# A change to a kernel

A Trainium2 kernel in raw Bass for eight cores. Each change is traced through the code before it is run; then its result is given, and at the end why.

## The inputs

The reference program's inputs, by name, type and shape, before any split over the cores:

~~~text
x: float32 [8, 112, 512]
ctx_2048: float32 [8, 375, 512]
mask_Bx1xSxS2_ff0: float32 [8, 1, 112, 375]
L0_xattn_ln1_scale: float32 [512]
L0_xattn_ln1_offset: float32 [512]
L0_xattn_wq1: float32 [512, 2048]
L0_xattn_bq1: float32 [2048]
L0_xattn_wk1: float32 [512, 2048]
L0_xattn_bk1: float32 [2048]
L0_xattn_wv1: float32 [512, 2048]
L0_xattn_bv1: float32 [2048]
L0_xattn_wo1: float32 [2048, 512]
L0_xattn_bo1: float32 [512]
L0_xattn_bias_k1: float32 [1, 1, 16, 128]
L0_xattn_bias_v1: float32 [1, 1, 16, 128]
L0_xattn_ln2_scale: float32 [512]
L0_xattn_ln2_offset: float32 [512]
L0_xattn_wq2: float32 [512, 2048]
L0_xattn_bq2: float32 [2048]
L0_xattn_wk2: float32 [512, 2048]
L0_xattn_bk2: float32 [2048]
L0_xattn_wv2: float32 [512, 2048]
L0_xattn_bv2: float32 [2048]
L0_xattn_wo2: float32 [2048, 512]
L0_xattn_bo2: float32 [512]
L0_xattn_bias_k2: float32 [1, 1, 16, 128]
L0_xattn_bias_v2: float32 [1, 1, 16, 128]
L0_xattn_ln_mlp_scale: float32 [512]
L0_xattn_ln_mlp_offset: float32 [512]
L0_xattn_w_fc1: float32 [512, 2048]
L0_xattn_b_fc1: float32 [2048]
L0_xattn_w_fc2: float32 [2048, 512]
L0_xattn_b_fc2: float32 [512]
L1_xattn_Wq: float32 [512, 512]
L1_xattn_bq: float32 [512]
L1_xattn_Wk: float32 [512, 128]
L1_xattn_bk: float32 [128]
L1_xattn_Wv: float32 [512, 128]
L1_xattn_bv: float32 [128]
L1_xattn_Wo: float32 [512, 512]
L1_xattn_bo: float32 [512]
L1_xattn_gamma: float32 [512]
L1_xattn_beta: float32 [512]
~~~

## The kernel

This version passes the check below. Parts that the changes do not touch are left out, as marked.

~~~python
from contextlib import ExitStack
import numpy as np
import concourse.bass as bass
from concourse import mybir
from concourse.alu_op_type import AluOpType as ALU
F32 = mybir.dt.float32
F32R = mybir.dt.float32r
ACT = mybir.ActivationFunctionType
AX = mybir.AxisListType
CORES = 8
P = 128
S, D = 112, 512
T = 375
T1 = T + 1
C = D // P
LAYERS = 2
H, HD = 16, 128
HG = 4
G = H // HG
GROUPS = LAYERS * G
TILES = [(0, 128), (128, 128), (256, T1 - 256)]
NT = len(TILES)
F = 2048
MG = F // D
KV, HS = 8, 16
J = 4
PAIRS = KV // 2
ORDER = [2 * p + a for a in range(2) for p in range(PAIRS)]
PICK = HS + PAIRS * P
PW = NT * P
# ... lines 31 to 33 left out
LN_STEPS = 6
PASSES = ((0, 0), (0, 1), (1, 0))
RAW = 3
KT = 6
PR = 4
PS = 3
TB = 4
P_BK, P_BV, P_BIASK = (i * LAYERS * H for i in range(3))
P_NORM = 3 * LAYERS * H
# ... lines 43 to 45 left out
P_ALL = P_BV1 + 1
BODY_BLOCKS = [
# ... lines 48 to 56 left out
FIRST_BLOCKS = [("K", 0), ("Q", 0), ("V", 0), ("K", 1)]
LAST_BLOCKS = [("A", 2), ("A", 3), ("B", 0), ("B", 1), ("B", 2), ("B", 3), ("LQ", 0), ("LO", 0)]
BLOCKS = FIRST_BLOCKS + sum(BODY_BLOCKS, []) + LAST_BLOCKS
BLOCK = {name: b for b, name in enumerate(BLOCKS)}
SLOT = {"K": 0, "Q": 1, "O": 2, "V": 3}
LAST_SLOT = {("K1", 0): 0, ("A", 0): 1, ("A", 1): 3, ("A", 2): 2, ("A", 3): 0, ("B", 0): 1, ("B", 1): 3, ("B", 2): 2, ("B", 3): 0,
             ("LQ", 0): 1, ("LO", 0): 3}
POOL_BLOCKS = [name for name in BLOCKS if name in (("V", 0), ("A", 2), ("B", 1), ("LQ", 0), ("LO", 0)) or name[0] == "O"
               or name[0] == "Q" and name[1] % G]
DVE_BLOCKS = [name for name in BLOCKS if name not in POOL_BLOCKS]
PT_TILES = 16
PT_ACT = [(k, t) for k in range(KV) for t in range(NT) if t == 0 or t == 2 and k % 4 == 3]
PT_DVE = [(k, t) for k in range(KV) for t in range(NT) if (k, t) not in PT_ACT]
def pt_tile(k, t):
    n = NT * k + t
    return n if n < PT_TILES else (n - PT_TILES) % J * NT + (n - PT_TILES) // J
def pt_free(k, t):
    return max(0, (NT * k + t - PT_TILES) // J + 1)
def low_count(name, chunk):
    if name in POOL_BLOCKS:
        return "w_lo_pool", 4 * POOL_BLOCKS.index(name) + chunk + 1
    return "w_lo", 4 * DVE_BLOCKS.index(name) + chunk + 1
def slot_of(name):
    return LAST_SLOT.get(name, SLOT.get(name[0]))
# ... lines 81 to 96 left out
NUMBER = {name: n for n, name in enumerate(projections())}
# ... lines 98 to 112 left out
def loads(b):
    return 16 * (b // RAW + (1 if b % RAW else 0))
def build(nc, x_d, ctx_d, mask_d, w_d, wv_d, par_d, pick_d, rows_d, qrow_d, vrow_d, gb_d, out_d):
    st = ExitStack()
    with st:
        def sb(name, shape, dt=F32):
            return st.enter_context(nc.sbuf_tensor(name, shape, dt))
        def sem(name):
            return st.enter_context(nc.semaphore(name))
        def f32(ap):
            return ap.bitcast(F32)
        def after(eng, s, count):
            if count > 0:
                eng.wait_ge(s, count)
        bank = [st.enter_context(nc.psum_tensor(f"bank{i}", [P, 512], F32)) for i in range(8)]
# ... lines 128 to 164 left out
        rz = sb("rz", [S, PR])
        zsum1 = sb("zsum1", [S, J, KV])
        p_sb = p_all[0:S, :].rearrange("p (s t) -> p s t", s=PS * J)
# ... lines 168 to 211 left out
        def wait_low(eng, name, chunk=3):
            s, count = low_count(name, chunk)
            eng.wait_ge(by_name[s], count)
        def weight_parts(name, chunk):
            b, cols = BLOCK[name], slice(chunk * D, (chunk + 1) * D)
            return w_split[:, slot_of(name), 0, cols], w_split[:, slot_of(name), 1, cols], w_raw[:, b % RAW, cols]
        def weights(name, lo):
            return w_split[:, slot_of(name), lo, :].rearrange("p (c n) -> p c n", c=4)
# ... lines 220 to 231 left out
            def load_query_row(w):
                if w:
                    sp.wait_ge(proj_out, NUMBER["Q", w - 1, 0] + 1)
                sp.dma_start(q_row[:, :], qrow_d[w:w + 1, :].partition_broadcast(S)).then_inc(q_row_loaded, 16)
            def load(b):
                for w in range(GROUPS):
                    if b == BLOCK[BODY_BLOCKS[w][0]] + RAW:
                        load_query_row(w + 1)
                wait_low(sp, BLOCKS[b - RAW])
                sp.dma_start(w_raw[:, b % RAW, :], w_d[b]).then_inc(w_loaded[b % RAW], 16)
# ... lines 242 to 260 left out
        def _(pool):
# ... lines 262 to 273 left out
            def key_columns(w):
                for h in range(HG):
                    n = HG * w + h
                    after(pool, s_mm, n - KT + 1)
                    pool.tensor_copy(kT_s[:, n % KT, :, 0:1], f32(kbias_s[:, :, n:n + 1])).then_inc(k_col, 1)
            def inverse_root(times):
                pool.wait_ge(ln_step, LN_STEPS * times + 3)
                pool.tensor_tensor(rstd[:, 1:2], rstd[:, 0:1], rstd[:, 3:4], ALU.pow).then_inc(root, 1)
            def add_bias_row(i):
                if i == 0:
                    pool.wait_ge(rows_loaded, 16)
                if i < 3:
                    pool.wait_ge(hn_out, i + 1)
                else:
                    pool.wait_ge(ht_mm, 5)
                pool.tensor_tensor(x_sb[:, :], x_sb[:, :], bo[:, i, :], ALU.add).then_inc(bo_add, 1)
            def value_row(w):
                pool.wait_ge(proj_out, NUMBER["V", w, 0] + 1)
                pool.dma_start(f32(v_s[0:1, :, 0, :]), f32(vbias_s[w:w + 1, :, :])).then_inc(v_row, 16)
            def split(name):
                for c in range(4):
                    hi, lo, full = weight_parts(name, c)
                    pool.wait_ge(w_hi, 4 * BLOCK[name] + c + 1)
                    pool.tensor_tensor(lo, full, f32(hi), ALU.subtract).then_inc(w_lo_pool, 1)
# ... lines 298 to 306 left out
            pool.wait_ge(pool_step, 4)
            pool.memset(p_sb[:, 0:PR, T1:PW], 0.0).then_inc(pads, 1)
            add_bias_row(0)
            for w in range(GROUPS):
# ... lines 311 to 314 left out
                if w == 0:
                    pool.wait_ge(wv_hi, 1)
                    pool.wait_ge(wv_lo, 1)
                    pool.wait_ge(pick_out, 1)
                    pool.memset(p_sb[:, PR:PS * J, T:PW], 0.0).then_inc(pads, 1)
                    pool.memset(v_wide[:, :, :, :], 0.0).then_inc(pads, 1)
                if w < GROUPS - 1:
# ... lines 322 to 326 left out
            pool.wait_ge(t_mm, HG * GROUPS)
            pool.memset(p_sb[:, 0:PR, T:T1], 0.0).then_inc(pads, 1)
            pool.memset(f32(kh_all[:, :, 0:1]), 0.0).then_inc(pads, 1)
            for name in (("B", 1), ("LQ", 0), ("LO", 0)):
# ... lines 331 to 334 left out
        def _(act):
            def split(b, c):
                name = BLOCKS[b]
                if b == 0:
                    act.wait_ge(first_loaded[c], 16)
                elif c == 0:
                    act.wait_ge(w_loaded[b % RAW], loads(b))
                    if release(name):
                        s, count = release(name)
                        act.wait_ge(by_name[s], count)
                hi, _, full = weight_parts(name, c)
                act.activation(hi, full, ACT.Copy).then_inc(w_hi, 1)
            def key_hi(w, h):
                n = HG * w + h
                act.wait_ge(proj_mm, NUMBER["K", w, h] + 1)
                after(act, s_mm, n - KT + 1)
                act.activation(kT_s[:, n % KT, 0, 1:T1], proj[NUMBER["K", w, h] % 3][:, 1:T1], ACT.Identity,
                               bias=par[:, P_BK + n:P_BK + n + 1]).then_inc(k_hi, 1)
            def value_hi(w, i):
                rows = TILES[i][1]
                act.wait_ge(proj_mm, NUMBER["V", w, i] + 1)
                after(act, pv_mm, HG * w)
                act.activation(v_s[0:rows, 0, i, :], proj[NUMBER["V", w, i] % 3][0:rows, :], ACT.Copy).then_inc(v_hi, 1)
            def exps(w, h):
                n = HG * w + h
                if n == 0:
                    act.wait_ge(pads, 1)
                act.wait_ge(max_done, n + 1)
                after(act, t_mm, n - PR + 1)
                act.activation(p_sb[:, n % PR, 0:T1], s_ps[n % 2][0:S, 0:T1], ACT.Exp, bias=nmax[:, n % PR:n % PR + 1],
                               accum_out=zsum[:, n % PR:n % PR + 1]).then_inc(exp_done, 1)
            def probs_hi(w, h):
                n = HG * w + h
                act.wait_ge(t_mm, n + 1)
                after(act, pv_mm, n - 1)
                act.activation(pT_s[:, n % 2, 0, :], t_ps[:, 0:NT * S], ACT.Copy).then_inc(pt_hi, 1)
            def heads_part(w, pair):
                act.wait_ge(pv_mm, HG * w + 2 * pair + 2)
                after(act, o_lo, 2 * w)
                act.activation(wide[:, 2 * pair:2 * pair + 2, :],
                               pv_ps[pair][:, 0:4 * S].rearrange("p (h l q) -> p h l q", h=2, l=2)[:, :, 1, :], ACT.Copy
                               ).then_inc(o_part, 1)
            def heads_hi(w, pair):
                hs = slice(2 * pair, 2 * pair + 2)
                act.wait_ge(o_add, 2 * w + pair + 1)
                after(act, y_mm, w)
                act.activation(oT_s[:, 0, hs], wide[:, hs, :], ACT.Copy).then_inc(o_hi, 1)
            def queries_hi(w):
                act.wait_ge(qt_mm, w + 1)
                act.activation(qT_s[:, 0], t_ps[:, 0:HG * S].rearrange("p (h q) -> p h q", h=HG), ACT.Copy, scale=SCALE0
                               ).then_inc(q_hi, 1)
            def input_hi(times):
                if times == 0:
                    act.wait_ge(par_loaded, 16)
                act.wait_ge(ht_mm, times + 1)
                at = P_NORM + times * 2 * C
                for c in range(2):
                    act.activation(hT[:, c, :], t_ps[:, c * S:(c + 1) * S], ACT.Identity, scale=par[:, at + c:at + c + 1],
                                   bias=par[:, at + C + c:at + C + c + 1]).then_inc(ht_act, 1)
                act.wait_ge(ht_act, 2 * (times + 1))
                act.activation(hb_s[:, 0, 0:2, :], hT[:, 0:2, :], ACT.Copy).then_inc(hb_hi, 1)
                act.wait_ge(ht_dve, 2 * (times + 1))
                act.activation(hb_s[:, 0, 2:4, :], hT[:, 2:4, :], ACT.Copy).then_inc(hb_hi, 1)
            def values1_weights(w):
                if w == 0:
                    act.wait_ge(wv_loaded, 16)
                    act.activation(wv_s[:, 0, :], wv_raw, ACT.Copy).then_inc(wv_hi, 1)
            def pick_matrix(w):
                if w == 0:
                    act.wait_ge(pick_loaded, 16)
                    act.activation(pick[:, :], pick_raw, ACT.Copy).then_inc(pick_out, 1)
            def load_table(i, function):
                act.activation(scratch[:, i:i + 1], par[0:S, 0:1], function, scale=0.0)
            def body_split(w):
                base = BLOCK[BODY_BLOCKS[w][0]]
                def some(first, end):
                    for k in range(first, end):
                        split(base + k // 4, k % 4)
                return some
            def body_first(w):
                some = body_split(w)
                some(0, 4)
                exps(w, 0)
                exps(w, 1)
                key_hi(w + 1, 0)
                key_hi(w + 1, 1)
                probs_hi(w, 0)
                probs_hi(w, 1)
                exps(w, 2)
                exps(w, 3)
                values1_weights(w)
                heads_part(w, 0)
                probs_hi(w, 2)
                some(4, 6)
                key_hi(w + 1, 2)
                probs_hi(w, 3)
                some(6, 8)
                heads_part(w, 1)
                heads_hi(w, 0)
                heads_hi(w, 1)
                queries_hi(w + 1)
                pick_matrix(w)
                some(8, 12)
                key_hi(w + 1, 3)
            def body(w):
                some = body_split(w)
                some(0, 3)
                exps(w, 0)
                value_hi(w, 0)
                exps(w, 1)
                some(3, 9)
                value_hi(w, 1)
                value_hi(w, 2)
                probs_hi(w, 0)
                probs_hi(w, 1)
                exps(w, 2)
                key_hi(w + 1, 0)
                key_hi(w + 1, 1)
                exps(w, 3)
                probs_hi(w, 2)
                heads_part(w, 0)
                some(9, 13)
                probs_hi(w, 3)
                some(13, 16)
                key_hi(w + 1, 2)
                heads_part(w, 1)
                heads_hi(w, 0)
                heads_hi(w, 1)
                queries_hi(w + 1)
                key_hi(w + 1, 3)
            def body_last(w):
                some = body_split(w)
                some(0, 6)
                exps(w, 0)
                exps(w, 1)
                probs_hi(w, 0)
                value_hi(w, 0)
                exps(w, 2)
                exps(w, 3)
                value_hi(w, 1)
                some(6, 7)
                value_hi(w, 2)
                probs_hi(w, 1)
                some(7, 10)
                probs_hi(w, 2)
                some(10, 12)
                probs_hi(w, 3)
                some(12, 13)
                heads_part(w, 0)
                key_hi(w + 1, 0)
                key_hi(w + 1, 1)
                heads_part(w, 1)
                heads_hi(w, 0)
                heads_hi(w, 1)
                key_hi(w + 1, 2)
                some(13, 16)
# ... lines 491 to 497 left out
            def keys1_hi(c):
                n = NUMBER["K1", 0, c]
                act.wait_ge(proj_mm, n + 1)
                if c == 0:
                    act.wait_ge(s_mm, HG * GROUPS)
                act.activation(kh_all[:, c, 1:T1], proj[n % 3][:, 1:T1], ACT.Identity,
                               bias=par[:, P_BK1 + c:P_BK1 + c + 1]).then_inc(k1_hi, 1)
            def split_all(name, part=range(4)):
                for c in part:
                    split(BLOCK[name], c)
            def gelus(m):
                act.wait_ge(gt_mm, m + 1)
                after(act, g_lo, m - 1)
                for f in range(HG):
                    act.activation(g32[m % 2][:, f, :], (t_ps, o_ps)[m % 2][:, f * S:(f + 1) * S], ACT.Gelu,
                                   bias=par[:, P_FC1 + HG * m + f:P_FC1 + HG * m + f + 1]).then_inc(gelu_done, 1)
            for c in range(C):
                act.wait_ge(ctx_loaded[c], 16)
                act.activation(ctx_s[:, 0, c, 1:T1], ctx_in[:, c, :], ACT.Copy).then_inc(ctx_hi, 1)
                split(0, c)
            split_all(("Q", 0))
# ... lines 519 to 525 left out
            split(BLOCK["K", 1], 0)
            split(BLOCK["K", 1], 1)
            queries_hi(0)
            split(BLOCK["K", 1], 2)
            split(BLOCK["K", 1], 3)
            value_hi(0, 0)
            value_hi(0, 1)
            value_hi(0, 2)
            for w in range(GROUPS - 1):
                (body_first if w % G == 0 else body_last if w % G == G - 1 else body)(w)
            w = GROUPS - 1
            some = body_split(w)
            some(0, 4)
            exps(w, 0)
            exps(w, 1)
            some(4, 6)
            value_hi(w, 0)
            probs_hi(w, 0)
            some(6, 9)
            exps(w, 2)
            value_hi(w, 1)
            probs_hi(w, 1)
            exps(w, 3)
            value_hi(w, 2)
            some(9, 12)
            probs_hi(w, 2)
            keys1_hi(0)
            probs_hi(w, 3)
            heads_part(w, 0)
            heads_part(w, 1)
            heads_hi(w, 0)
            heads_hi(w, 1)
            keys1_hi(1)
            some(12, 16)
            load_table(0, ACT.Gelu)
            keys1_hi(2)
            split_all(("A", 2))
            input_hi(LAYERS)
            keys1_hi(3)
            split_all(("A", 3))
# ... lines 566 to 576 left out
            for half in range(2):
                act.wait_ge(ht_mm, 4 + half)
                act.activation(hb_s[:, 0, 2 * half:2 * half + 2, :], q1_ps[half][:, 0:2 * S].rearrange("p (c q) -> p c q", c=2),
                               ACT.Copy).then_inc(hb_hi, 1)
            for half in range(2):
                act.wait_ge(qt_mm, GROUPS + half + 1)
                act.activation(qT_s[:, 0, 2 * half:2 * half + 2, :], q1_ps[half][:, 0:2 * S].rearrange("p (j q) -> p j q", j=2),
                               ACT.Copy, scale=SCALE1).then_inc(q_hi, 1)
            def picked_out(c):
                act.wait_ge(pick_mm, c + 1)
                act.activation(qh_all[:, c], t1_ps[c][:, 0:J * S].rearrange("p (j q) -> p j q", j=J), ACT.Copy
                               ).then_inc(qh_act, 1)
            def exps1(k, js):
                for j in js:
                    act.wait_ge(max1_done, J * k + j + 1)
                    i = k % PS * J + j
                    act.activation(p_sb[:, i, 0:T], p_sb[:, i, 0:T], ACT.Exp, bias=nmax1[:, i:i + 1], scale=-1.0,
                                   accum_out=zsum1[:, j, ORDER[k]:ORDER[k] + 1]).then_inc(exp1, 1)
            def probs1_out(k, t):
                if (k, t) in PT_ACT:
                    act.wait_ge(t1_mm, NT * k + t + 1)
                    after(act, pv1_mm, pt_free(k, t))
                    act.activation(pT1[pt_tile(k, t)], t1_ps[(NT * k + t) % TB][:, 0:J * S], ACT.Copy).then_inc(pt1_act, 1)
            picked_out(0)
            picked_out(2)
# ... lines 602 to 613 left out
            act.wait_ge(z_mm, 1)
            act.activation(z_sb[:, :, :], s_ps[0][:, 0:J * S].rearrange("p (j q) -> p j q", j=J), ACT.Copy).then_inc(z_out, 1)
            for half in range(2):
                js = slice(2 * half, 2 * half + 2)
# ... lines 618 to 620 left out
        def _(pe):
            done = [0]
            def product(out, pairs, part=None, weight=None):
                for i in part or range(len(pairs)):
                    l, r = pairs[i]
                    if weight:
                        wait_low(pe, weight, i)
                    for k, (a, b) in enumerate(PASSES):
                        mm = pe.matmul(out, l(a), r(b), start=(i == 0 and k == 0),
                                       stop=(i == len(pairs) - 1 and k == len(PASSES) - 1))
                return mm
            def projection(name, rows, cols, pairs, part=None, weight=None):
                n = NUMBER[name]
                if part is None or 0 in part:
                    assert n == done[0]
                    after(pe, proj_out, n - 2)
                mm = product(proj[n % 3][0:rows, 0:cols], pairs, part, weight)
                if part is None or len(pairs) - 1 in part:
                    mm.then_inc(proj_mm, 1)
                    done[0] += 1
            def keys(w, h, part=None):
                projection(("K", w, h), P, T1, [
                    (lambda l, c=c: weights(("K", w), l)[:, c, h * P:(h + 1) * P], lambda l, c=c: ctx_s[:, l, c, :])
                    for c in range(C)], part, ("K", w) if h == 0 else None)
            def values(w, i, part=None):
                first, rows = TILES[i]
                projection(("V", w, i), rows, D, [
                    (lambda l, c=c: ctx_s[:, l, c, first:first + rows], lambda l, c=c: weights(("V", w), l)[:, c, :])
                    for c in range(C)], part, ("V", w) if i == 0 else None)
            def from_input(name, block_name, times, part=range(C)):
                for c in part:
                    if c % 2 == 0:
                        pe.wait_ge(hb_lo, 2 * times - 1 + c // 2)
                    projection(name, S, D, [(lambda l, c=c: hb_s[:, l, c, :], lambda l, c=c: weights(block_name, l)[:, c, :])
                                            for c in range(C)], range(c, c + 1), block_name)
            def queries(w, part=range(C)):
                from_input(("Q", w, 0), ("Q", w), w // G + 1, part)
            def queries_turn(w, name):
                pe.wait_ge(proj_out, NUMBER[name] + 1)
                after(pe, pt_lo, HG * w)
                for h in range(HG):
                    mm = pe.transpose(t_ps[:, h * S:(h + 1) * S], q_sb[:, h * P:(h + 1) * P], ident[0:S, 0:S])
                mm.then_inc(qt_mm, 1)
            def scores(w, h):
                n = HG * w + h
                if h == 0:
                    pe.wait_ge(q_lo, w + 1)
                pe.wait_ge(proj_out, NUMBER["K", w, h] + 1)
                pe.wait_ge(k_col, n + 1)
                after(pe, exp_done, n - 1)
                product(s_ps[n % 2][0:S, 0:T1], [(lambda l: qT_s[:, l, h, :], lambda l: kT_s[:, n % KT, l, :])]).then_inc(s_mm, 1)
            def probs_turn(w, h):
                n = HG * w + h
                pe.wait_ge(p_norm, n + 1)
                after(pe, pt_lo, n)
                for t in range(NT):
                    mm = pe.transpose(t_ps[:, t * S:(t + 1) * S], p_sb[:, n % PR, t * P:(t + 1) * P], ident[0:S, 0:S])
                mm.then_inc(t_mm, 1)
# ... lines 679 to 695 left out
            def project(w, name, part=range(HG)):
                for h in part:
                    if h == 0:
                        pe.wait_ge(o_add, 2 * (w + 1))
                    if h % 2 == 0:
                        pe.wait_ge(o_lo, 2 * w + h // 2 + 1)
                    mm = product(y_ps[0:S, :], [(lambda l, h=h: oT_s[:, l, h, :], lambda l, h=h: weights(name, l)[:, h, :])
                                                for h in range(HG)], range(h, h + 1), name)
                if HG - 1 in part:
                    mm.then_inc(y_mm, 1)
            def turn_input(times, src):
                for c in range(C):
                    mm = pe.transpose((t_ps, y_ps)[c // 2][:, c % 2 * S:(c % 2 + 1) * S], src[:, c * P:(c + 1) * P],
                                      ident[0:S, 0:S])
                mm.then_inc(ht_mm, 1)
            def turn_normed(times):
                pe.wait_ge(hn_out, times + 1)
                after(pe, pt_lo, HG * G * times)
                turn_input(times, hn)
# ... lines 715 to 761 left out
            def body_last(w):
# ... lines 763 to 789 left out
                values(w + 1, 2, range(3, 4))
            def keys1(c, part=None):
                wk = lambda l, i: weights(("K1", 0), l)[:, i, c * P:(c + 1) * P]
                projection(("K1", 0, c), P, T1, [(lambda l, i=i: wk(l, i), lambda l, i=i: ctx_s[:, l, i, :]) for i in range(C)],
                           part, ("K1", 0) if c == 0 else None)
# ... lines 795 to 808 left out
            def fc1(m, part=range(C)):
                from_input(("F", m, 0), ("A", m), LAYERS + 1, part)
            def fc1_turn(m):
                pe.wait_ge(proj_out, NUMBER["F", m, 0] + 1)
                after(pe, gelu_done, HG * (m - 1))
                for f in range(HG):
                    mm = pe.transpose((t_ps, o_ps)[m % 2][:, f * S:(f + 1) * S], f_sb[:, m % 2, f * P:(f + 1) * P], ident[0:S, 0:S])
                mm.then_inc(gt_mm, 1)
            def fc2_part(m, f, half):
                cols = slice(half * D // 2, (half + 1) * D // 2)
                for k, (a, b) in enumerate(PASSES):
                    mm = pe.matmul(f2_ps[half][0:S, 0:D // 2], g_s[:, m % 2, a, f, :], weights(("B", m), b)[:, f, cols],
                                   start=(m == 0 and f == 0 and k == 0), stop=(m == MG - 1 and f == HG - 1 and k == 2))
                return mm
# ... lines 823 to 911 left out
            def pick_pair(c):
                pe.wait_ge(q_lo, GROUPS + 2)
                if c == 0:
                    pe.wait_ge(pick_out, 1)
                    pe.wait_ge(proj_out, NUMBER["V1", 0, 0] + 1)
                for l in range(2):
                    first = c * P + HS * (1 - l)
                    mm = pe.matmul(t1_ps[c][:, 0:J * S], pick[:, first:first + P],
                                   qT_s[:, l, :, :].rearrange("p j q -> p (j q)"), start=(l == 0), stop=(l == 1))
                mm.then_inc(pick_mm, 1)
            def picked(c):
                pe.wait_ge((qh_act, qh_dve)[c % 2], c // 2 + 1)
            def scores1(k, j):
                c, rows = ORDER[k] // 2, slice(ORDER[k] % 2 * 4 * HS, (ORDER[k] % 2 + 1) * 4 * HS)
                n = J * k + j
                if j == 0:
                    picked(c)
                if n == 0:
                    pe.wait_ge(proj_out, NUMBER["K1", 0, PAIRS - 1] + 1)
                    pe.wait_ge(pads, 5)
                after(pe, max1_done, n - 2)
                pe.matmul(s1_ps[n % 3][0:S, 0:T1], qh_all[rows, c, j, :], kh_all[rows, c, :],
                          start=True, stop=True).then_inc(s1_mm, 1)
            def turned_out(k, t):
                if (k, t) in PT_ACT:
                    pe.wait_ge(pt1_act, PT_ACT.index((k, t)) + 1)
                else:
                    pe.wait_ge(pt1_dve, PT_DVE.index((k, t)) + 1)
            def probs1_turn(k, t):
                n = NT * k + t
                if t == 0:
                    pe.wait_ge(exp1, J * (k + 1))
                if n >= TB:
                    turned_out((n - TB) // NT, (n - TB) % NT)
                else:
                    picked(n)
                for j in range(J):
                    mm = pe.transpose(t1_ps[n % TB][:, j * S:(j + 1) * S], p_sb[:, k % PS * J + j, t * P:(t + 1) * P],
                                      ident[0:S, 0:S])
                mm.then_inc(t1_mm, 1)
            def heads1_out(half, t):
                if half == 0 and t == 0:
                    pe.wait_ge(o_add, 2 * GROUPS)
                for k in range(PAIRS * half, PAIRS * (half + 1)):
                    turned_out(k, t)
                rows = P if t < NT - 1 else T - (NT - 1) * P
                for c in range(PAIRS):
                    k = PAIRS * half + c
                    mm = pe.matmul(o_ps[2 * HS * c:2 * HS * (c + 1), 0:J * S], v_wide[0:rows, t, ORDER[k], :],
                                   pT1[pt_tile(k, t)][0:rows, :], start=(half == 0 and t == 0), stop=(half == 1 and t == NT - 1))
                mm.then_inc(pv1_mm, 1)
# ... lines 963 to 1002 left out
        def _(dve):
            def low(out_hi, out_lo, full, s_hi, count, s_lo):
                dve.wait_ge(s_hi, count)
                dve.tensor_tensor(out_lo, full, f32(out_hi), ALU.subtract).then_inc(s_lo, 1)
            def split(b, c):
                if BLOCKS[b] in DVE_BLOCKS:
                    hi, lo, full = weight_parts(BLOCKS[b], c)
                    low(hi, lo, full, w_hi, 4 * b + c + 1, w_lo)
            def key_lo(w, h):
                n = HG * w + h
                dve.wait_ge(k_hi, n + 1)
                dve.scalar_tensor_tensor(kT_s[:, n % KT, 1, 1:T1], proj[NUMBER["K", w, h] % 3][:, 1:T1],
                                         par[:, P_BK + n:P_BK + n + 1], f32(kT_s[:, n % KT, 0, 1:T1]),
                                         ALU.add, ALU.subtract).then_inc(proj_out, 1)
            def value_lo(w, i):
                rows = TILES[i][1]
                low(v_s[0:rows, 0, i, :], v_s[0:rows, 1, i, :], proj[NUMBER["V", w, i] % 3][0:rows, :], v_hi, NT * w + i + 1, proj_out)
            def row_max(w, h):
                n = HG * w + h
                dve.wait_ge(s_mm, n + 1)
                dve.tensor_reduce(nmax[:, n % PR:n % PR + 1], s_ps[n % 2][0:S, 0:T1], AX.X, ALU.max, negate=True).then_inc(max_done, 1)
            def normalise(w, h):
                n = HG * w + h
                dve.wait_ge(exp_done, n + 1)
                dve.reciprocal(rz[:, n % PR:n % PR + 1], zsum[:, n % PR:n % PR + 1]).then_inc(z_inv, 1)
                dve.wait_ge(z_inv, n + 1)
                dve.tensor_scalar(p_sb[:, n % PR, 0:T1], p_sb[:, n % PR, 0:T1], rz[:, n % PR:n % PR + 1], None,
                                  ALU.mult).then_inc(p_norm, 1)
            def probs_lo(w, h):
                n = HG * w + h
                low(pT_s[:, n % 2, 0, :], pT_s[:, n % 2, 1, :], t_ps[:, 0:NT * S], pt_hi, n + 1, pt_lo)
            def heads_add(w, pair):
                dve.wait_ge(o_part, 2 * w + pair + 1)
                for h in range(2 * pair, 2 * pair + 2):
                    first, bias = h % 2 * 2 * S, P_BV + HG * w + h
                    ins = dve.scalar_tensor_tensor(wide[:, h, :], pv_ps[pair][:, first:first + S], par[:, bias:bias + 1],
                                                   wide[:, h, :], ALU.add, ALU.add)
                ins.then_inc(o_add, 1)
            def heads_lo(w, pair):
                hs = slice(2 * pair, 2 * pair + 2)
                low(oT_s[:, 0, hs], oT_s[:, 1, hs], wide[:, hs, :], o_hi, 2 * w + pair + 1, o_lo)
            def queries_out(name):
                dve.wait_ge(proj_mm, NUMBER[name] + 1)
                dve.wait_ge(q_row_loaded, 16 * (name[1] + 1))
                after(dve, qt_mm, name[1])
                dve.tensor_tensor(q_sb[:, :], proj[NUMBER[name] % 3][0:S, :], q_row[:, :], ALU.add).then_inc(proj_out, 1)
            def queries_lo(w):
                dve.wait_ge(q_hi, w + 1)
                dve.scalar_tensor_tensor(qT_s[:, 1], t_ps[:, 0:HG * S].rearrange("p (h q) -> p h q", h=HG), SCALE0,
                                         f32(qT_s[:, 0]), ALU.mult, ALU.subtract).then_inc(q_lo, 1)
            def add_out(n, s, count):
                dve.wait_ge(s, count)
                dve.wait_ge(bo_add, n // G + 1 if n < GROUPS else 4)
                after(dve, y_add, n)
                dve.tensor_tensor(x_sb[:, :], x_sb[:, :], y_ps[0:S, :], ALU.add).then_inc(y_add, 1)
            def values1_weights(w):
                if w == 0:
                    low(wv_s[:, 0, :], wv_s[:, 1, :], wv_raw, wv_hi, 1, wv_lo)
            def row_stats(times, eps):
                base = LN_STEPS * times
                if times == 0:
                    dve.wait_ge(x_loaded, 16)
                else:
                    dve.wait_ge(y_add, G * times)
                dve.bn_stats(stats[:, :], x_sb[:, :]).then_inc(ln_step, 1)
                dve.wait_ge(ln_step, base + 1)
                dve.bn_aggr(mv[:, :], stats[:, :]).then_inc(ln_step, 1)
                dve.wait_ge(ln_step, base + 2)
                dve.tensor_scalar(rstd[:, 0:1], mv[:, 1:2], eps, None, ALU.add).then_inc(ln_step, 1)
            def inverse_deviation(times):
                base = LN_STEPS * times + 3
                v, r, a = rstd[:, 0:1], rstd[:, 1:2], rstd[:, 2:3]
                dve.wait_ge(root, times + 1)
                dve.wait_ge(ln_step, base)
                dve.scalar_tensor_tensor(a, r, v, r, ALU.mult, ALU.mult).then_inc(ln_step, 1)
                dve.wait_ge(ln_step, base + 1)
                dve.tensor_scalar(a, a, -0.5, 1.5, ALU.mult, ALU.add).then_inc(ln_step, 1)
                dve.wait_ge(ln_step, base + 2)
                dve.tensor_tensor(r, r, a, ALU.mult).then_inc(ln_step, 1)
                dve.wait_ge(ln_step, base + 3)
            def normed(times):
                dve.tensor_scalar(hn[:, :], x_sb[:, :], mv[:, 0:1], rstd[:, 1:2], ALU.subtract, ALU.mult).then_inc(hn_out, 1)
            def input_lo(times):
                if times == 0:
                    dve.wait_ge(par_loaded, 16)
                dve.wait_ge(ht_mm, times + 1)
                at = P_NORM + times * 2 * C
                for c in range(2, 4):
                    dve.tensor_scalar(hT[:, c, :], y_ps[:, (c - 2) * S:(c - 1) * S], par[:, at + c:at + c + 1],
                                      par[:, at + C + c:at + C + c + 1], ALU.mult, ALU.add).then_inc(ht_dve, 1)
                for half in range(2):
                    cs = slice(2 * half, 2 * half + 2)
                    low(hb_s[:, 0, cs, :], hb_s[:, 1, cs, :], hT[:, cs, :], hb_hi, 2 * times + half + 1, hb_lo)
            def body_split(w):
                base = BLOCK[BODY_BLOCKS[w][0]]
                def some(first, end):
                    for k in range(first, end):
                        split(base + k // 4, k % 4)
                return some
            def split_all(name, part=range(4)):
                for c in part:
                    split(BLOCK[name], c)
            def body_first(w):
                some = body_split(w)
                row_max(w, 0)
                row_max(w, 1)
                normalise(w, 0)
                normalise(w, 1)
                row_max(w, 2)
                probs_lo(w, 0)
                key_lo(w + 1, 0)
                row_max(w, 3)
                probs_lo(w, 1)
                normalise(w, 2)
                normalise(w, 3)
                heads_add(w, 0)
                probs_lo(w, 2)
                key_lo(w + 1, 1)
                key_lo(w + 1, 2)
                probs_lo(w, 3)
                queries_out(("Q", w + 1, 0))
                values1_weights(w)
                heads_add(w, 1)
                heads_lo(w, 0)
                heads_lo(w, 1)
                queries_lo(w + 1)
                some(8, 12)
                add_out(w, y_mm, w + 1)
                key_lo(w + 1, 3)
            def body(w):
                some = body_split(w)
                row_max(w, 0)
                row_max(w, 1)
                normalise(w, 0)
                normalise(w, 1)
                some(0, 2)
                value_lo(w, 0)
                some(2, 4)
                value_lo(w, 1)
                value_lo(w, 2)
                probs_lo(w, 0)
                row_max(w, 2)
                row_max(w, 3)
                probs_lo(w, 1)
                normalise(w, 2)
                key_lo(w + 1, 0)
                probs_lo(w, 2)
                normalise(w, 3)
                key_lo(w + 1, 1)
                queries_out(("Q", w + 1, 0))
                probs_lo(w, 3)
                some(12, 15)
                heads_add(w, 0)
                heads_add(w, 1)
                heads_lo(w, 0)
                heads_lo(w, 1)
                key_lo(w + 1, 2)
                key_lo(w + 1, 3)
                queries_lo(w + 1)
                some(15, 16)
                add_out(w, y_mm, w + 1)
            def body_last(w):
                some = body_split(w)
                times = (w + 1) // G
                row_max(w, 0)
                row_max(w, 1)
                normalise(w, 0)
                some(0, 4)
                normalise(w, 1)
                row_max(w, 2)
                row_max(w, 3)
                probs_lo(w, 0)
                value_lo(w, 0)
                value_lo(w, 1)
                value_lo(w, 2)
                probs_lo(w, 1)
                normalise(w, 2)
                normalise(w, 3)
                some(8, 9)
                probs_lo(w, 2)
                some(9, 11)
                probs_lo(w, 3)
                heads_add(w, 0)
                heads_add(w, 1)
                heads_lo(w, 0)
                key_lo(w + 1, 0)
                heads_lo(w, 1)
                some(11, 13)
                key_lo(w + 1, 1)
                key_lo(w + 1, 2)
                add_out(w, y_mm, w + 1)
                row_stats(times, EPS0)
                some(13, 14)
# ... lines 1196 to 1208 left out
            def keys1_lo(c):
                n = NUMBER["K1", 0, c]
                dve.wait_ge(k1_hi, c + 1)
                for a in range(2):
                    rows = slice((4 * a + 2) * HS, 4 * (a + 1) * HS)
                    dve.scalar_tensor_tensor(kh_all[rows, c, 1:T1], proj[n % 3][rows, 1:T1], par[rows, P_BK1 + c:P_BK1 + c + 1],
                                             f32(kh_all[rows, c, 1:T1]), ALU.add, ALU.subtract
                                             ).then_inc((k1_lo, proj_out)[a], 1)
            def values1_out():
                dve.wait_ge(pads, 3)
                dve.wait_ge(proj_mm, NUMBER["V1", 0, 0] + 1)
                for t in range(NT):
                    rows = P if t < NT - 1 else T - (NT - 1) * P
                    for a in range(2):
                        src = proj[NUMBER["V1", 0, 0] % 3][0:rows, t * P:(t + 1) * P].rearrange("p (c n) -> p c n", c=PAIRS)
                        ins = dve.tensor_copy(v_wide[0:rows, t, a::2, a * HS:(a + 1) * HS], src[:, :, a * HS:(a + 1) * HS])
                ins.then_inc(proj_out, 1)
            def fc1_out(m):
                dve.wait_ge(proj_mm, NUMBER["F", m, 0] + 1)
                after(dve, gt_mm, m - 1)
                dve.tensor_copy(f_sb[:, m % 2, :], proj[NUMBER["F", m, 0] % 3][0:S, :]).then_inc(proj_out, 1)
            def gelu_parts(m):
                after(dve, fc2_mm, m - 1)
                dve.wait_ge(gelu_done, HG * (m + 1))
                dve.tensor_copy(g_s[:, m % 2, 0], g32[m % 2][:, :, :]).then_inc(g_hi, 1)
                low(g_s[:, m % 2, 0], g_s[:, m % 2, 1], g32[m % 2][:, :, :], g_hi, m + 1, g_lo)
            dve.wait_ge(consts, 2)
            for c in range(C):
                low(ctx_s[:, 0, c, 1:T1], ctx_s[:, 1, c, 1:T1], ctx_in[:, c, :], ctx_hi, c + 1, ctx_lo)
                split(0, c)
                if c == 1:
# ... lines 1240 to 1251 left out
            queries_out(("Q", 0, 0))
            split(BLOCK["K", 1], 0)
            queries_lo(0)
            split(BLOCK["K", 1], 1)
            split(BLOCK["K", 1], 2)
            split(BLOCK["K", 1], 3)
            value_lo(0, 0)
            value_lo(0, 1)
            value_lo(0, 2)
            for w in range(GROUPS - 1):
                (body_first if w % G == 0 else body_last if w % G == G - 1 else body)(w)
            w = GROUPS - 1
            some = body_split(w)
            row_max(w, 0)
            row_max(w, 1)
            normalise(w, 0)
            some(0, 3)
            row_max(w, 2)
            some(3, 4)
            probs_lo(w, 0)
            normalise(w, 1)
            value_lo(w, 0)
            value_lo(w, 1)
            row_max(w, 3)
            probs_lo(w, 1)
            normalise(w, 2)
            normalise(w, 3)
            value_lo(w, 2)
            some(8, 10)
            probs_lo(w, 2)
            some(10, 11)
            probs_lo(w, 3)
            some(11, 12)
            heads_add(w, 0)
            heads_add(w, 1)
            heads_lo(w, 0)
            heads_lo(w, 1)
            keys1_lo(0)
            keys1_lo(1)
            add_out(w, y_mm, w + 1)
            row_stats(LAYERS, EPS0)
            some(12, 13)
# ... lines 1294 to 1329 left out
            for half in range(2):
                js = slice(2 * half, 2 * half + 2)
                dve.wait_ge(q_hi, GROUPS + half + 1)
                dve.scalar_tensor_tensor(qT_s[:, 1, js, :], q1_ps[half][:, 0:2 * S].rearrange("p (j q) -> p j q", j=2), SCALE1,
                                         f32(qT_s[:, 0, js, :]), ALU.mult, ALU.subtract).then_inc(q_lo, 1)
            def picked_out(c):
                dve.wait_ge(pick_mm, c + 1)
                dve.tensor_copy(qh_all[:, c], t1_ps[c][:, 0:J * S].rearrange("p (j q) -> p j q", j=J)).then_inc(qh_dve, 1)
            def masked(k, js):
                if k == 0:
                    dve.wait_ge(mask_loaded, 16)
                    dve.wait_ge(pads, 4)
                after(dve, t1_mm, NT * (k - PS + 1))
                for j in js:
                    i = k % PS * J + j
                    n = J * k + j
                    dve.wait_ge(s1_mm, n + 1)
                    dve.tensor_tensor_reduce(p_sb[:, i, 0:T], s1_ps[n % 3][0:S, 1:T1], mask_sb[:, :], -1.0, 3.4e38,
                                             ALU.add, ALU.min, nmax1[:, i:i + 1]).then_inc(max1_done, 1)
            def probs1_out(k, t):
                if (k, t) in PT_DVE:
                    dve.wait_ge(t1_mm, NT * k + t + 1)
                    after(dve, pv1_mm, pt_free(k, t))
                    dve.tensor_copy(pT1[pt_tile(k, t)], t1_ps[(NT * k + t) % TB][:, 0:J * S]).then_inc(pt1_dve, 1)
# ... lines 1354 to 1374 left out
            for half in range(2):
                js = slice(2 * half, 2 * half + 2)
                dve.tensor_tensor(wide[:, js, :], o_ps[:, 2 * half * S:2 * (half + 1) * S].rearrange("p (j q) -> p j q", j=2),
                                  z_sb[:, js, :], ALU.mult).then_inc(o_norm, 1)
            for half in range(2):
                js = slice(2 * half, 2 * half + 2)
# ... lines 1381 to 1395 left out
            dve.wait_ge(ln_step, base + 2)
            dve.tensor_scalar(rstd[:, 0:1], mv[:, 1:2], EPS1, None, ALU.add).then_inc(ln_step, 1)
            dve.wait_ge(gb_loaded, 16)
            dve.scalar_tensor_tensor(x_sb[:, :], x_sb[:, :], mv[:, 0:1], gb[:, 0, :], ALU.subtract, ALU.mult).then_inc(fin, 1)
            inverse_deviation(3)
            dve.wait_ge(fin, 1)
            for half in range(2):
                cols = slice(half * D // 2, (half + 1) * D // 2)
                dve.scalar_tensor_tensor(x_sb[:, cols], x_sb[:, cols], rstd[:, 1:2], gb[:, 1, cols], ALU.mult, ALU.add).then_inc(fin, 1)
def lay_out(a):
    f = {k: np.asarray(v) for k, v in a.items()}
    def w_in(w):
        return w.reshape(C, P, -1).transpose(1, 0, 2).reshape(P, -1)
    L = lambda name, i: f[f"L0_xattn_{name}{i + 1}"]
    by_j = lambda v: v.reshape(v.shape[:-1] + (KV, J, HS)).swapaxes(-3, -2).reshape(v.shape)
    def four_times(v):
        v = v.reshape(v.shape[:-1] + (KV, 1, HS))
        return np.concatenate([v] * 4, axis=-2).reshape(v.shape[:-3] + (4 * KV * HS,))
# ... lines 1414 to 1451 left out
def kernel(**inputs):
    import concourse.bacc as bacc
    from concourse.bass_utils import run_bass_kernel_spmd
    nc = bacc.Bacc("TRN2", target_bir_lowering=False, num_devices=1)
    cores = [{k: np.ascontiguousarray(v) for k, v in core.items()} for core in lay_out(inputs)]
    args = [nc.dram_tensor(k, v.shape, mybir.dt.from_np(v.dtype), kind="ExternalInput").ap() for k, v in cores[0].items()]
    out = nc.dram_tensor("out", (S, D), F32, kind="ExternalOutput").ap()
    build(nc, *args, out)
    r = run_bass_kernel_spmd(nc, cores, core_ids=list(range(CORES)))
    return np.stack([r.results[b]["out"] for b in range(CORES)])
~~~

## The check

Each version is built for the chip and then run in the instruction-level simulator with its race detector on. The run must end, and the outputs must be finite and agree with the reference within bounds. A version can fail by a data race, a semaphore race, a deadlock, NaN or inf, wrong values, a read of memory that it has not written, or a refusal by the build. The simulator fills memory that was never written with NaN and refuses most reads of bytes that still belong to an earlier tile.

## Change 1, to the kernel above

~~~diff
--- before.py
+++ after.py
@@ -363,6 +363,11 @@
                 after(act, t_mm, n - PR + 1)
                 act.activation(p_sb[:, n % PR, 0:T1], s_ps[n % 2][0:S, 0:T1], ACT.Exp, bias=nmax[:, n % PR:n % PR + 1],
                                accum_out=zsum[:, n % PR:n % PR + 1]).then_inc(exp_done, 1)
+            def normalise(w, h):
+                n = HG * w + h
+                act.wait_ge(z_inv, n + 1)
+                act.activation(p_sb[:, n % PR, 0:T1], p_sb[:, n % PR, 0:T1], ACT.Copy, scale=rz[:, n % PR:n % PR + 1]
+                               ).then_inc(p_norm, 1)
             def probs_hi(w, h):
                 n = HG * w + h
                 act.wait_ge(t_mm, n + 1)
@@ -416,13 +421,17 @@
                 some(0, 4)
                 exps(w, 0)
                 exps(w, 1)
+                normalise(w, 0)
                 key_hi(w + 1, 0)
+                normalise(w, 1)
                 key_hi(w + 1, 1)
                 probs_hi(w, 0)
                 probs_hi(w, 1)
                 exps(w, 2)
                 exps(w, 3)
+                normalise(w, 2)
                 values1_weights(w)
+                normalise(w, 3)
                 heads_part(w, 0)
                 probs_hi(w, 2)
                 some(4, 6)
@@ -442,16 +451,21 @@
                 exps(w, 0)
                 value_hi(w, 0)
                 exps(w, 1)
-                some(3, 9)
+                normalise(w, 0)
+                some(3, 4)
+                normalise(w, 1)
+                some(4, 9)
                 value_hi(w, 1)
                 value_hi(w, 2)
                 probs_hi(w, 0)
                 probs_hi(w, 1)
                 exps(w, 2)
                 key_hi(w + 1, 0)
+                normalise(w, 2)
                 key_hi(w + 1, 1)
                 exps(w, 3)
                 probs_hi(w, 2)
+                normalise(w, 3)
                 heads_part(w, 0)
                 some(9, 13)
                 probs_hi(w, 3)
@@ -467,11 +481,15 @@
                 some(0, 6)
                 exps(w, 0)
                 exps(w, 1)
+                normalise(w, 0)
                 probs_hi(w, 0)
+                normalise(w, 1)
                 value_hi(w, 0)
                 exps(w, 2)
                 exps(w, 3)
+                normalise(w, 2)
                 value_hi(w, 1)
+                normalise(w, 3)
                 some(6, 7)
                 value_hi(w, 2)
                 probs_hi(w, 1)
@@ -538,15 +556,20 @@
             some(0, 4)
             exps(w, 0)
             exps(w, 1)
-            some(4, 6)
+            normalise(w, 0)
+            some(4, 5)
+            normalise(w, 1)
+            some(5, 6)
             value_hi(w, 0)
             probs_hi(w, 0)
             some(6, 9)
             exps(w, 2)
             value_hi(w, 1)
+            normalise(w, 2)
             probs_hi(w, 1)
             exps(w, 3)
             value_hi(w, 2)
+            normalise(w, 3)
             some(9, 12)
             probs_hi(w, 2)
             keys1_hi(0)
@@ -1021,13 +1044,10 @@
                 n = HG * w + h
                 dve.wait_ge(s_mm, n + 1)
                 dve.tensor_reduce(nmax[:, n % PR:n % PR + 1], s_ps[n % 2][0:S, 0:T1], AX.X, ALU.max, negate=True).then_inc(max_done, 1)
-            def normalise(w, h):
+            def inverse_sum(w, h):
                 n = HG * w + h
                 dve.wait_ge(exp_done, n + 1)
                 dve.reciprocal(rz[:, n % PR:n % PR + 1], zsum[:, n % PR:n % PR + 1]).then_inc(z_inv, 1)
-                dve.wait_ge(z_inv, n + 1)
-                dve.tensor_scalar(p_sb[:, n % PR, 0:T1], p_sb[:, n % PR, 0:T1], rz[:, n % PR:n % PR + 1], None,
-                                  ALU.mult).then_inc(p_norm, 1)
             def probs_lo(w, h):
                 n = HG * w + h
                 low(pT_s[:, n % 2, 0, :], pT_s[:, n % 2, 1, :], t_ps[:, 0:NT * S], pt_hi, n + 1, pt_lo)
@@ -1106,15 +1126,15 @@
                 some = body_split(w)
                 row_max(w, 0)
                 row_max(w, 1)
-                normalise(w, 0)
-                normalise(w, 1)
+                inverse_sum(w, 0)
+                inverse_sum(w, 1)
                 row_max(w, 2)
                 probs_lo(w, 0)
                 key_lo(w + 1, 0)
                 row_max(w, 3)
                 probs_lo(w, 1)
-                normalise(w, 2)
-                normalise(w, 3)
+                inverse_sum(w, 2)
+                inverse_sum(w, 3)
                 heads_add(w, 0)
                 probs_lo(w, 2)
                 key_lo(w + 1, 1)
@@ -1133,8 +1153,8 @@
                 some = body_split(w)
                 row_max(w, 0)
                 row_max(w, 1)
-                normalise(w, 0)
-                normalise(w, 1)
+                inverse_sum(w, 0)
+                inverse_sum(w, 1)
                 some(0, 2)
                 value_lo(w, 0)
                 some(2, 4)
@@ -1144,10 +1164,10 @@
                 row_max(w, 2)
                 row_max(w, 3)
                 probs_lo(w, 1)
-                normalise(w, 2)
+                inverse_sum(w, 2)
                 key_lo(w + 1, 0)
                 probs_lo(w, 2)
-                normalise(w, 3)
+                inverse_sum(w, 3)
                 key_lo(w + 1, 1)
                 queries_out(("Q", w + 1, 0))
                 probs_lo(w, 3)
@@ -1166,18 +1186,18 @@
                 times = (w + 1) // G
                 row_max(w, 0)
                 row_max(w, 1)
-                normalise(w, 0)
+                inverse_sum(w, 0)
                 some(0, 4)
-                normalise(w, 1)
+                inverse_sum(w, 1)
                 row_max(w, 2)
                 row_max(w, 3)
                 probs_lo(w, 0)
+                inverse_sum(w, 2)
                 value_lo(w, 0)
+                inverse_sum(w, 3)
                 value_lo(w, 1)
                 value_lo(w, 2)
                 probs_lo(w, 1)
-                normalise(w, 2)
-                normalise(w, 3)
                 some(8, 9)
                 probs_lo(w, 2)
                 some(9, 11)
@@ -1264,18 +1284,18 @@
             some = body_split(w)
             row_max(w, 0)
             row_max(w, 1)
-            normalise(w, 0)
+            inverse_sum(w, 0)
             some(0, 3)
+            inverse_sum(w, 1)
             row_max(w, 2)
             some(3, 4)
             probs_lo(w, 0)
-            normalise(w, 1)
             value_lo(w, 0)
+            inverse_sum(w, 2)
             value_lo(w, 1)
             row_max(w, 3)
             probs_lo(w, 1)
-            normalise(w, 2)
-            normalise(w, 3)
+            inverse_sum(w, 3)
             value_lo(w, 2)
             some(8, 10)
             probs_lo(w, 2)
~~~

### Trace

1. The diff in its order.
- ACT gains `normalise(w, h)`: waits `z_inv >= n+1`, multiplies `p_sb[:, n % PR, 0:T1]` in place by `rz[:, n % PR]` with `ACT.Copy`, increments `p_norm`.
- ACT `body_first`: four calls added, after `exps(w,1)`, `key_hi(w+1,0)`, `exps(w,3)` and `values1_weights(w)`.
- ACT `body`: four calls; `some(3, 9)` becomes `some(3,4)` and `some(4,9)`.
- ACT `body_last`: four calls.
- ACT for w = 7: four calls; `some(4,6)` becomes `some(4,5)` and `some(5,6)`.
- DVE `normalise` becomes `inverse_sum`: the reciprocal stays; the self-wait on `z_inv` and the `tensor_scalar` go.
- DVE `body_first` and `body`: names only. `body_last` and w = 7: some calls also move. No buffer, bank or shape changes.

2. Is the new instruction legal? `p_sb[:, n % PR, 0:T1]` is SBUF, [112, 376]; `rz` is `[S, PR]`, so its column is [112, 1]. The Trainium skill's ScalarE LUT page allows scale as an immediate or a per-partition pointer, and lists copy among the functions in every table set. `input_hi` already passes pointer scales, with Identity; `queries_hi` passes a scale to Copy. The result is p * rz with default bias, the same value as `ALU.mult`. Legal, and numerically equal to rounding.

3. Does the ACT read see finished `p_sb` and `rz`? For n = 0: `exps` increments `exp_done` to 1, `inverse_sum` waits `exp_done >= 1`, writes `rz[:,0]`, makes `z_inv` 1, and ACT waits `z_inv >= 1`. The chain covers both the same-engine exp write and the DVE write. At n = 31, the counts are 32 throughout. Each semaphore has one incrementing engine, in order of n.

4. `rz` slot reuse now crosses engines. Can the reciprocal for n = 4 overwrite `rz[:,0]` while ACT still reads it for n = 0? It waits `exp_done >= 5`; `exps` for n = 4 waits `t_mm >= 1`; `probs_turn` for n = 0 waits `p_norm >= 1`, incremented by the ACT multiply on completion. Ordered. For n = 31, `t_mm >= 28` implies `p_norm >= 28`, covering n = 27.

5. `zsum` reuse: `exps` for n = 4 writes column 0 after `t_mm >= 1`, hence `p_norm >= 1`, hence `z_inv >= 1`; the reciprocal has read it. `p_sb` reuse rests on the same `t_mm` wait. `nmax` is untouched: `scores` waits `exp_done >= n-1`.

6. The removed DVE wait and multiply: did later DVE work lean on them? `probs_lo` waits `pt_hi`, behind `t_mm` and `p_norm`. `masked(0, ...)` writes `p_sb` slots 0..3 and waits `pads >= 4`. The pool's last two memsets follow `pool.wait_ge(t_mm, HG * GROUPS)`, so all 32 ACT multiplies are complete. The first pad memset covers `T1:PW`, disjoint from `0:T1`.

7. Deadlock, `body_first` (w = 0, 4). ACT: exps 0, exps 1, norm 0, key 0, norm 1, key 1, probs_hi 0, 1, exps 2, 3, norm 2, weights, norm 3. DVE: max 0, 1, inv 0, 1, max 2, lo 0, key_lo 0, max 3, lo 1, inv 2, 3. Norms 0 and 1 need only the two exps. Does PE want norm 1 before keys(w+1,0)? `probs_turn(w,1)` waits `pt_lo >= n`, that is `probs_lo(w,0)`, fed by `probs_hi(w,0)`, which ACT issues after both key copies in the old order too. So PE must already run those keys first. inv 2 needs probs_hi 1 and k_hi 0, both earlier on ACT. No cycle.

8. `body` (w = 1, 2, 5, 6). Norm 0 and norm 1 need inv 0 and inv 1, directly after max 0 and 1. `some(3,4)` has c = 3, so no load wait moves. Norm 2 needs inv 2, behind max 3 and probs_lo 1; ACT has issued probs_hi 1, and scores 3 needs only `exp_done` through exps 1. Could PE need key_hi 1 before scores 3? That would need key_lo 1, which DVE issued after max 3 before as well. Norm 3 needs inv 3 behind key_lo 0 and probs_lo 2, whose ACT halves precede it.

9. One question in `body`: ACT issues `key_hi(w+1,0)` before norm 2. If PE issued `probs_turn(w,2)` before finishing keys(w+1,0), there would be a cycle. The old order does not exclude that, since p_norm came from DVE before key_lo 0. PE's `body` is left out, so this stays open. Norm 3 is safe: `probs_turn(w,3)` needs probs_lo 2, hence probs_hi 2, already behind key_hi 1.

10. `body_last` (w = 3). ACT: exps 0, 1, norm 0, probs_hi 0, norm 1, value_hi 0, exps 2, 3, norm 2, value_hi 1, norm 3. DVE: inv 0, some(0,4), inv 1, max 2, 3, lo 0, inv 2, value_lo 0, inv 3. `some(0,4)` is fed by ACT `some(0,6)`. inv 2 needs probs_hi 0 and exps 2; inv 3 needs value_hi 0 and exps 3. All precede the matching ACT wait. PE's values 0 and 1 must precede turns 2 and 3, because those need probs_lo 1 and 2, fed by probs_hi 1 and 2, which ACT issues after the value copies.

11. w = 7. `some(4,5)` has c = 0, so it waits for its load and possibly a release (`release` is left out) before norm 1. Can that wait need turn 1? Turn 1 needs probs_lo 0, fed by probs_hi 0, which ACT always placed after `some(4,6)`. It cannot. DVE inv 1 needs some(0,3) and exps 1. inv 2 needs exps 2 and value_hi 0; it now stands before value_lo 1, but value_hi 1 was always after exps 2, so `some(6,9)` and exps 2 cannot have depended on value_lo 1. inv 3 follows max 3 and probs_lo 1, fed by probs_hi 1, and ACT reaches exps 3 afterwards and then norm 3. Values 2 must precede turn 3 through probs_hi 2. No cycle.

12. Weighing: data, slot reuse and counts are ordered by waits, and the operand is legal. The riskiest new access is the cross-engine reuse of `rz`, closed by `after(act, t_mm, n - PR + 1)` with `pe.wait_ge(p_norm, n + 1)`. What remains includes the unprinted PE order around turn 2 in `body`; a deadlock there is a residual risk. No fault follows from the printed lines, so a pass is forecast.

Verdict before the run: it passes the check (chance of passing: 85 in 100).

### Result

The version passed the check. It also gave the right result on a Trainium2 chip.

## Why change 1 passed

A near version deadlocked:

~~~text
DeadlockException: Deadlock detected!
simulate(): machine quiescent with 26 timeline(s) still parked — deadlock:
  core 0 I-111: parked on SemWait { wait: SyncWait { sync_type: semaphore, id: 189, ant_name: Some("w_lo_pool"), wait_mode: sem_ge_imm, wait_value: Some(32), wait_reg: None }, receive_overhead_ns: 0 }
  core 0 I-2247: parked on SemWait { wait: SyncWait { sync_type: semaphore, id: 157, ant_name: Some("proj_out"), wait_mode: sem_ge_imm, wait_value: Some(32), wait_reg: None }, receive_overhead_ns: 12 }
[cut]
~~~

From that version to this one:

~~~diff
--- before.py
+++ after.py
@@ -1193,10 +1193,10 @@
                 row_max(w, 3)
                 probs_lo(w, 0)
+                inverse_sum(w, 2)
                 value_lo(w, 0)
+                inverse_sum(w, 3)
                 value_lo(w, 1)
                 value_lo(w, 2)
                 probs_lo(w, 1)
-                inverse_sum(w, 2)
-                inverse_sum(w, 3)
                 some(8, 9)
                 probs_lo(w, 2)
@@ -1287,13 +1287,13 @@
             inverse_sum(w, 0)
             some(0, 3)
+            inverse_sum(w, 1)
             row_max(w, 2)
             some(3, 4)
             probs_lo(w, 0)
-            inverse_sum(w, 1)
             value_lo(w, 0)
+            inverse_sum(w, 2)
             value_lo(w, 1)
             row_max(w, 3)
             probs_lo(w, 1)
-            inverse_sum(w, 2)
             inverse_sum(w, 3)
             value_lo(w, 2)
~~~

The change makes `normalise` on ACT wait for the reciprocal on DVE, and both queues run in program order. No DVE instruction ahead of `inverse_sum(w, h)` may therefore need an ACT instruction behind `normalise(w, h)`. The code sets this rule.

The tightest place is `body_last`. ACT issues `normalise(w, 2)` before `value_hi(w, 1)`, while `value_lo(w, 1)` on DVE waits for `v_hi`. Placing `inverse_sum(w, 2)` before `value_lo(w, 0)` keeps it safe: its `exps(w, 2)` is already ahead on ACT.

In the near version that call stood after `value_lo(w, 1)` and `probs_lo(w, 1)`. ACT then waits for `z_inv`, DVE waits for `v_hi`, and neither moves.

The last group, w = 7, had two more such knots. `probs_lo(w, 0)` stood before `inverse_sum(w, 1)`, and `probs_lo(w, 1)` before `inverse_sum(w, 2)`. The matching `probs_hi` calls come after those normalises on ACT.

The message prints only waits on `w_lo_pool` and `proj_out` at 32, likely downstream of the knot, and the ACT and DVE pair is not shown. Eight projections a group make 32 after four groups, so the stop is likely at w = 3, in `body_last`.

The trace in hindsight. The forecast was right. Steps 10 and 11 decided it: they list, for `body_last` and w = 7, what stands ahead of each reciprocal, including the moved ones. Step 9 left open whether PE could run turn 2 before finishing `keys(w+1,0)` in `body`; that rested on left-out PE lines, and the pass settles it for this program. Step 11 left `release` unseen but closed its question from the order of `some(4,6)` and `probs_hi(w, 0)` alone. The trace named the `rz` reuse as the riskiest access, and its waits do close it. The near version shows that the order between the two queues was the sharper risk.

To carry over. When half of a step moves to another in-order engine, take each new cross-engine wait and check that nothing queued before its producer needs something queued after its consumer. Do this separately in every hand-written schedule, since `body_last` and the last group differed from the others.
